# A change to a kernel

A Trainium2 kernel in Tile for eight cores. Each change is traced through the code before it is run; then its result is given, and at the end why.

## The inputs

From the reference program:

~~~python
kernel_name = 'mk_macaron_d1_jaxref_r8_aa2826'
_drawn_inputs = setup_float32
def setup_float32(seed: int=0):
    np.random.seed(seed)
    _w = jnp.asarray
    def _L0_attn_setup():
        import jax, jax.numpy as jnp
        import numpy as np
        from math import sqrt
        ROPE_BASE = 6000.0
        def _rope_tables(seq_len, rope_dim, dtype):
            inv_freq = 1.0 / ROPE_BASE ** (jnp.arange(0, rope_dim, 2, dtype=jnp.float32) / rope_dim)
            t = jnp.arange(seq_len, dtype=jnp.float32)
            freqs = jnp.outer(t, inv_freq)
            emb = jnp.concatenate([freqs, freqs], axis=-1)
            return (jnp.cos(emb).astype(dtype), jnp.sin(emb).astype(dtype))
        def _rotate_half(x):
            x1, x2 = jnp.split(x, 2, axis=-1)
            return jnp.concatenate([-x2, x1], axis=-1)
        key = jax.random.key(0)
        k1, k2, k3 = jax.random.split(key, 3)
        B, S, D = (2, 256, 128)
        H, DK = (16, 64)
        x = jax.random.normal(k1, (B, S, D), dtype=jnp.float32)
        W_qkv = jax.random.normal(k2, (3, H, DK, D), dtype=jnp.float32) * 0.02
        W_o = jax.random.normal(k3, (D, H * DK), dtype=jnp.float32) * 0.02
        return {'x': x, 'W_qkv': W_qkv, 'W_o': W_o}
    _L0_attn_in = _L0_attn_setup()
    def _L0_ffn_setup():
        import jax, jax.numpy as jnp
        import numpy as np
        B, S, D, H, DOUT, E, K = (4, 256, 128, 128, 128, 8, 2)
        key = jax.random.key(0)
        k1, k2, k3, k4 = jax.random.split(key, 4)
        x = jax.random.normal(k1, (B, S, D), dtype=jnp.float32)
        Wr = jax.random.normal(k2, (D, E), dtype=jnp.float32) * 0.02
        Wi = jax.random.normal(k3, (E, D, H), dtype=jnp.float32) * 0.02
        Wo = jax.random.normal(k4, (E, H, DOUT), dtype=jnp.float32) * 0.02
        return {'x': x, 'Wr': Wr, 'Wi': Wi, 'Wo': Wo}
    _L0_ffn_in = _L0_ffn_setup()
    _d = {'L0_attn_x': _L0_attn_in['x'], 'L0_attn_W_qkv': _L0_attn_in['W_qkv'], 'L0_attn_W_o': _L0_attn_in['W_o'], 'L0_ffn_Wr': _L0_ffn_in['Wr'], 'L0_ffn_Wi': _L0_ffn_in['Wi'], 'L0_ffn_Wo': _L0_ffn_in['Wo']}
    _x0 = _d['L0_attn_x']
    _d['L0_attn_x'] = jax.random.normal(jax.random.fold_in(jax.random.key(0), 1), (16, 512, 128), dtype=_x0.dtype)
    del _x0
    return _d
def setup_float32(seed=0):
    import zlib
    import numpy as np
    out = dict(_drawn_inputs(seed))
    spreads = {}
    factors = {'L0_attn_W_qkv': 3.395,
     'L0_attn_W_o': 3.444,
     'L0_ffn_Wr': 5.525,
     'L0_ffn_Wi': 4.832,
     'L0_ffn_Wo': 4.82}
    for name, (base, spread) in spreads.items():
        noise = np.random.default_rng([zlib.crc32(name.encode()), seed]).standard_normal(out[name].shape)
        drawn = base * np.exp(spread * noise) if base else spread * noise
        out[name] = jnp.asarray(drawn.astype(out[name].dtype))
    for name, factor in factors.items():
        out[name] = (out[name] * factor).astype(out[name].dtype)
    return out
def setup_inputs():
    return {k: jnp.asarray(v).astype(jnp.bfloat16) for k, v in setup_float32(0).items()}
~~~

## The kernel

This version passes the check below. Parts that the changes do not touch are left out, as marked.

~~~python
import ml_dtypes
import numpy as np
import concourse.bass as bass
import concourse.tile as tile
from concourse import mybir
BF = mybir.dt.bfloat16
F32 = mybir.dt.float32
ACTF = mybir.ActivationFunctionType
ALU = mybir.AluOpType
AX = mybir.AxisListType
S = 512
D = 128
H = 16
DK = 64
E = 8
B = 2
NU = 4
UT = 256
ROPE_BASE = 6000.0
HP = {'OTq', 'OMq', 'F2q', 'f2qr', 'f2qs', 'OT', 'OM', 'F2h', 'f2s', 'f2rb'}
W = (9,1,1,1,1,8,2,3)
SAFE = 1.0e-25
ENG = mybir.EngineType
KEEP = (1,0,0,0)
KEEPQ = (1,0)
def input_shard_spec():
    return {"L0_attn_x": (("core_a", "core_b", "hbm"), None, None)}
def _rope_table():
# ... lines 29 to 32 left out
    emb = np.concatenate([freqs, freqs], axis=-1)
    cos, sin = np.cos(emb).T, np.sin(emb).T.copy()
    sin[: rope_dim // 2] *= -1.0
    cos4, sin4 = np.tile(cos, (4, 1)), np.tile(sin, (4, 1))
# ... lines 37 to 41 left out
class K:
    def __init__(self, tc, ins, outs):
        self.tc, self.nc, self.ins, self.out = tc, tc.nc, ins, outs[0]
    def run(self):
        tc, nc = self.tc, self.nc
        nc.scalar.preload_act_table_set("natural_log_exp_and_others")
        with (
            tc.sbuf_pool(name="per", bufs=1) as per,
            tc.sbuf_pool(name="wk", bufs=2) as wk,
            tc.tile_pool(name="dr", bufs=1, space=bass.MemoryType.DRAM) as dr,
            tc.psum_pool(name="ps", bufs=2) as ps,
        ):
            self.per, self.wk, self.ps, self.dr = per, wk, ps, dr
            every = per.tile([128, NU, 8, 2 * D], BF, name="every")
            self.every = every
            self.flags = per.tile([128, 8, 1], F32, name="flags")
            with tc.collective(
                replica_groups=[list(range(8))],
                shared_outs=[every[:], self.flags[:]],
                sems=NU + 2,
            ) as cc:
                self.cc = cc
# ... lines 64 to 67 left out
                while n < 40:
                    k = 2 if n < 12 else 1
                    if k == 2:
                        self.Aquad(n // 8, n % 8)
                    elif n < 24:
                        self.Apair(n // 8, n % 8)
                    else:
                        self.Aq(n // 8 - 3, n % 8)
                    for i in range(n, n + k):
                        for f, *a in sched.get(i, []):
                            if f.__name__ in HP:
                                with tc.high_priority():
                                    f(*a)
                            else:
                                f(*a)
                    n += k
                self.flushA()
                self.guard()
                self.OTq(1, 1)
                self.OMq(1)
                self.F2q(1)
                c = self.ctx["F2q", 1]
                self.ffn_router(c)
                self.products(c, 0, big=False, act=4)
                self.ffn_sum(c, 0, 1)
                self.sendq(1)
                for u in range(3):
                    cc.wait_inc(cc.sems[u], 16, acquire=[every[:, u]])
# ... lines 96 to 99 left out
    def store(self):
        nc = self.nc
        for u in range(NU):
            b, hf = u // 2, u % 2
            for t in range(2):
                dst = self.out.rearrange("(r b) (h t p) d -> b h t p r d", b=B, h=2, t=2)[b, hf, t]
                nc.sync.dma_start(out=dst, in_=self.every[:, u, :, t * D : (t + 1) * D])
    def guard(self):
        nc, wk = self.nc, self.wk
        rcs = self.rcs[:].rearrange("p u m a b -> p (u m a b)")
        chk = wk.tile([128, 128], F32, name="chk", bufs=1)
        ok = wk.tile([128, 1], F32, name="ok", bufs=1)
        self.okc = wk.tile([128, 1], F32, name="okc", bufs=1)
        ones = self.per.tile([128, 128], F32, name="ones")
        nc.gpsimd.memset(ones[:], 1.0)
        nc.vector.tensor_scalar(chk[:], rcs, SAFE, None, ALU.is_ge)
        nc.vector.scalar_tensor_tensor(chk[:], rcs, 1.0 / SAFE, chk[:], ALU.is_le, ALU.mult)
        nc.vector.tensor_reduce(ok[:], chk[:], axis=AX.X, op=ALU.min)
        p = self.ps.tile([128, 1], F32, name="ok_p", tag="o", bufs=2)
        nc.tensor.matmul(p[:], ones[:], ok[:], start=True, stop=True)
        nc.vector.tensor_copy(self.okc[:], p[:])
        self.cc.remote_dma_broadcast_einops(
            self.flags[:], self.okc[:], remote_sem=self.cc.sems[NU + 1], repeat="R p f -> S p R f"
        )
        self.cc.wait_inc(self.cc.sems[NU + 1], 16, acquire=[self.flags[:]])
        tot = wk.tile([128, 1], F32, name="tot", bufs=1)
        nc.vector.reduce_sum(tot[:], self.flags[:].rearrange("p r o -> p (r o)"), axis=AX.X)
        self.toti = wk.tile([128, 1], mybir.dt.int32, name="toti", bufs=1)
        nc.vector.tensor_copy(self.toti[:], tot[:])
    def fallback(self):
        nc, tc = self.nc, self.tc
        n_ok = nc.values_load(self.toti[0:1, 0:1], min_val=0, max_val=1024)
        with tc.If(n_ok < 1024):
            for u in range(NU):
# ... lines 134 to 138 left out
                if u % 2 == 1:
                    for v in (u - 1, u):
                        self.ats[v] = self.wk.tile([128, 2, H, DK], BF, name="at", bufs=3)
# ... lines 142 to 144 left out
                        for k in range(4):
                            self.OT(v, k)
                        self.OM(v)
            with tc.collective(
                replica_groups=[list(range(8))], shared_outs=[self.every[:]], sems=NU
            ) as cc:
                self.cc = cc
                for u in range(NU):
                    self.F2h(u)
                    c = self.ctx["F2", u]
                    self.ffn_router(c)
                    for t in range(2):
                        self.products(c, t, big=False)
                    self.ffn_sum(c, 0, 2)
                    self.send(u)
                for u in range(NU):
                    cc.wait_inc(cc.sems[u], 16, acquire=[self.every[:, u]])
            self.store()
    def attend(self, u, h, qt):
        nc, wk = self.nc, self.wk
# ... lines 165 to 171 left out
                    src[u][j : j + 32, i, 0, qt * 128 : qt * 128 + 128],
                    src[2 * b + kt // 2][j : j + 32, i, 1, (kt % 2) * 128 : (kt % 2) * 128 + 128],
                    start=src is self.rot,
                    stop=src is self.nop,
                    tile_position=(j, 0),
                )
        sf = wk.tile([128, 4, 128], F32, name="sf", tag="yprod1", bufs=4)
        nc.scalar.activation(sf[:, 0:nk], s[:, 0:nk], ACTF.Copy, scale=0.125)
        nc.gpsimd.affine_select(
            sf[:, nk - 1], sf[:, nk - 1], [[-1, 128]], ALU.is_ge, -3.0e38, base=0, channel_multiplier=1
        )
        mx = wk.tile([128, 1], F32, name="fmx", bufs=2)
        nc.vector.tensor_reduce(
            mx[:], sf[:, 0:nk].rearrange("p a b -> p (a b)"), axis=AX.X, op=ALU.max
        )
        nc.vector.tensor_scalar(mx[:], mx[:], -1.0, None, ALU.mult)
        pe = wk.tile([128, 4, 128], BF, name="pe", tag="yprod2", bufs=4)
        nc.scalar.activation(pe[:, 0:nk], sf[:, 0:nk], ACTF.Exp, bias=mx[:])
        tp = self.w_ps([128, 4, 128], BF, name="ft_p")
        for kt in range(nk):
            nc.tensor.transpose(tp[:, kt], pe[:, kt], self.ident[:])
        pT = wk.tile([128, 4, 128], BF, name="pT", tag="yprod2", bufs=4)
        nc.vector.tensor_copy(pT[:, 0:nk], tp[:, 0:nk])
        o = self.ps.tile([128, DK + 1], F32, name="fo_p", tag="o", bufs=2)
        for kt in range(nk):
            nc.tensor.matmul(
                o[:], pT[:, kt], self.V[2 * b + kt // 2][:, kt % 2, h], start=kt == 0, stop=kt == nk - 1
            )
        rc = wk.tile([128, 1], F32, name="frc", bufs=2)
        nc.vector.reciprocal(rc[:], o[:, DK : DK + 1])
        nc.vector.tensor_scalar(self.ats[u][:, qt, h], o[:, 0:DK], rc[:], None, ALU.mult)
    def prologue(self):
        self.ctx = {}
        with self.tc.manual_schedule(engines={ENG.PE, ENG.Activation, ENG.DVE}):
            self.head()
    def head(self):
        nc, wk = self.nc, self.wk
        self.warm(W[0])
        xin = self.x[:].rearrange("p b t d -> p (b t) d")
        xTb = self.per.tile([128, 8, D], BF, name="xTb1")
        g = self.per.tile([128, 8, E], F32, name="g8")
        st = wk.tile([128, 8, 6], F32, name="bnst")
        mv = wk.tile([128, 8, 2], F32, name="bnmv")
        rs = self.per.tile([128, 8], F32, name="rs8")
        c = dict(nt=8, xin=xin, xTb=xTb, g=g, prods={}, xo=[x[:] for x in self.x1])
        self.ctx["F1"] = c
        cb = [None, None]
        def xt(b):
            p = self.w_ps([128, 4, D], BF, name="xT_p")
            for t in range(4 * b, 4 * b + 4):
                nc.tensor.transpose(p[:, t - 4 * b], xin[:, t], self.ident[:])
                nc.vector.bn_stats(st[:, t], xin[:, t])
            nc.scalar.copy(xTb[:, 4 * b : 4 * b + 4], p[:])
            for t in range(4 * b, 4 * b + 4):
                nc.vector.bn_aggr(mv[:, t], st[:, t])
        def logits(b):
            lp = self.ps.tile([128, 4, E], F32, name="lg_p", tag="o", bufs=2)
            for t in range(4 * b, 4 * b + 4):
                nc.tensor.matmul(lp[:, t - 4 * b], xTb[:, t], self.wrh[:], start=True, stop=False)
                nc.tensor.matmul(lp[:, t - 4 * b], xTb[:, t], self.wrl[:], start=False, stop=True)
            r = rs[:, 4 * b : 4 * b + 4]
            nc.scalar.activation(r, mv[:, 4 * b : 4 * b + 4, 1], ACTF.Ln, bias=self.eps[:])
            nc.scalar.activation(r, r, ACTF.Exp, scale=-0.5)
            lg = wk.tile([128, 4, E], F32, name="lg4")
            nc.vector.tensor_copy(lg[:], lp[:])
            cb[b] = dict(nt=4, lg=lg, rs=r, gout=g[:, 4 * b : 4 * b + 4])
        xt(0)
        self.weights_router()
# ... lines 240 to 242 left out
        wiT = self.per.tile([128, E, D], BF, name="wiT")
        for e in range(E):
            nc.tensor.matmul(p[:, e], self.wi[:, e], self.cent[:], start=True, stop=True)
        nc.scalar.copy(wiT[:, 0:4], p[:, 0:4])
        nc.scalar.copy(wiT[:, 4:8], p[:, 4:8])
        self.ffn_router(cb[0])
        xt(1)
        self.warm(W[2])
        self.wall = self.per.tile([128, E, D], BF, name="wall")
        q = self.s_ps([128, E, D], name="wall_p")
        for e in range(E):
            nc.tensor.matmul(q[:, e], wiT[:, e], self.wo[:, e], start=True, stop=True)
        nc.scalar.copy(self.wall[:, 0:4], q[:, 0:4])
        nc.scalar.copy(self.wall[:, 4:8], q[:, 4:8])
        self.warm(W[3])
        wq0 = self.transpose8(self.wq_raw[0], "wq_p")
        self.products(c, 0, big=True)
        self.products(c, 1, big=True, act=4)
        self.weights_qk(0, wq0)
        self.weights_qk(1)
        logits(1)
        self.warm(W[4])
        self.ffn_sum(c, 0, 2)
        self.warm(W[5])
        self.LTs(0)
        self.LTx(0)
        self.warm(W[6])
        self.QKa(0, 0, big=True)
        self.QKn(0, 0)
        self.weights_v()
        self.warm(W[7])
        self.ffn_router(cb[1])
        self.VV(0, 0)
        self.VV(0, 1)
    def schedule(self):
        QKa, QKn, V, relay = self.QKa, self.QKn, self.VV, self.relayout
        OT, OM, LTs, LTx = self.OT, self.OM, self.LTs, self.LTx
        c1 = self.ctx["F1"]
        d = {}
        def at(n, *steps):
            d.setdefault(n, []).extend(steps)
        def qk(u, g):
            QKa(u, g)
            QKn(u, g)
        def f1g(t):
            self.gated(c1, t)
            self.gated(c1, t + 1)
        def f1s1(t):
            self.ffn_sum(c1, t, 2)
        def f1s(t):
            self.ffn_sum2(c1, t, 2)
        def f2rb(u):
            self.ffn_router(self.ctx["F2", u])
        def f2g(u):
            for t in range(2):
                self.products(self.ctx["F2", u], t, big=False, act=4 if u == 0 else 0)
        def f2s(u):
            self.ffn_sum(self.ctx["F2", u], 0, 2)
            self.send(u)
        F2h = self.F2h
        def f1p():
            self.products(c1, 2, big=False)
            self.products(c1, 3, big=False, act=4)
        at(0, (qk, 0, 1), (f1p,), (self.bcast_gates, c1, 4))
        at(1, (qk, 0, 2), (f1s1, 2), (LTs, 1))
# ... lines 308 to 316 left out
        at(10, (qk, 2, 2))
        at(11, (qk, 2, 3), (relay, 2, 1))
        at(12, (qk, 3, 0), (OT, 0, 0), (OT, 0, 1))
        at(13, (qk, 3, 1), (relay, 3, 0), (V, 3, 0))
        at(14, (qk, 3, 2), (V, 3, 1), (OT, 0, 2), (OT, 0, 3))
        at(15, (qk, 3, 3), (relay, 3, 1), (OM, 0))
        at(16, (F2h, 0))
        at(17, (OT, 1, 0), (OT, 1, 1))
        at(18, (OT, 1, 2), (OT, 1, 3), (f2rb, 0), (OM, 1))
        at(19, (f2g, 0), (F2h, 1))
        at(20, (f2s, 0))
        at(21, (f2rb, 1))
        at(22, (f2g, 1))
        def f2qg(t):
            self.products(self.ctx["F2q", t], 0, big=False)
        def f2qs(t):
            self.ffn_sum(self.ctx["F2q", t], 0, 1)
            self.sendq(t)
        def f2qr(t):
            self.ffn_router(self.ctx["F2q", t])
        at(23, (f2s, 1))
        at(24, (OT, 2, 0), (OT, 2, 1))
        at(25, (OT, 2, 2), (OT, 2, 3), (OM, 2))
        at(26, (F2h, 2))
        at(27, (f2rb, 2))
        at(28, (f2g, 2))
        at(30, (f2s, 2))
        at(32, (self.OTq, 0, 0), (self.OTq, 0, 1), (self.OMq, 0))
        at(33, (self.F2q, 0))
        at(34, (f2qr, 0))
        at(35, (f2qg, 0))
        at(36, (f2qs, 0))
        at(38, (self.OTq, 1, 0))
        return d
    def F2q(self, q):
        nc, wk = self.nc, self.wk
        if q == 0:
            self.res[3] = wk.tile([128, 2, D], BF, name="res")
        xin = self.x2[3][:, q : q + 1]
        p = self.w_ps([128, D], name="xTq_p")
        nc.tensor.transpose(p[:], xin[:, 0], self.identf[:])
        xTb = wk.tile([128, 1, D], BF, name="xTbq")
        xTf = wk.tile([128, D], F32, name="xTfq")
        nc.scalar.copy(xTf[:], p[:])
        nc.vector.tensor_copy(xTb[:, 0], p[:])
        lp = self.w_ps([128, E], name="lgq_p")
        nc.tensor.matmul(lp[:], xTf[:], self.wrf[:], start=True, stop=True)
        mv, rs = self.stats([xin[:, 0]], 1)
        lg = wk.tile([128, 1, E], F32, name="lg1")
        nc.vector.tensor_copy(lg[:, 0], lp[:])
        self.ctx["F2q", q] = dict(
            nt=1, xin=xin, xTb=xTb, lg=lg, prods={}, rs=rs, xo=[self.res[3][:, q : q + 1]]
        )
    def F2h(self, u):
        nc, wk = self.nc, self.wk
        self.res[u] = wk.tile([128, 2, D], BF, name="res")
        xin = self.x2[u][:]
        p = self.w_ps([128, 2, D], name="xTf_p")
        for t in range(2):
            nc.tensor.transpose(p[:, t], xin[:, t], self.identf[:])
        xTb = wk.tile([128, 2, D], BF, name="xTb")
        xTf = wk.tile([128, 2, D], F32, name="xTf")
        nc.scalar.copy(xTf[:], p[:])
        nc.gpsimd.tensor_copy(xTb[:], xTf[:])
        lp = self.w_ps([128, 2, E], name="lg_p")
        for t in range(2):
            nc.tensor.matmul(lp[:, t], xTf[:, t], self.wrf[:], start=True, stop=True)
        mv, rs = self.stats([xin[:, t] for t in range(2)], 2)
        lg = wk.tile([128, 2, E], F32, name="lg2")
        nc.vector.tensor_copy(lg[:], lp[:])
        self.ctx["F2", u] = dict(
            nt=2, xin=xin, xTb=xTb, lg=lg, prods={}, rs=rs, xo=[self.res[u][:]]
        )
    def w_ps(self, shape, dt=F32, name="w"):
        return self.ps.tile(shape, dt, name=name, tag="w", bufs=2)
    def s_ps(self, shape, dt=F32, name="sb"):
        return self.ps.tile(shape, dt, name=name, tag="s", bufs=2)
    def loads(self):
        nc, per, ins = self.nc, self.per, self.ins
        self.x = per.tile([128, B, 4, D], BF, name="x")
        xin = ins["L0_attn_x"].rearrange("b (t p) d -> p b t d", p=128)
        nc.sync.dma_start(out=self.x[:, 0], in_=xin[:, 0])
        self.wr = per.tile([128, E], BF, name="wr")
        nc.sync.dma_start(out=self.wr[:], in_=ins["L0_ffn_Wr"][:, :])
        nc.sync.dma_start(out=self.x[:, 1], in_=xin[:, 1])
        self.wi = per.tile([128, E, D], BF, name="wi")
        nc.scalar.dma_start(out=self.wi[:], in_=ins["L0_ffn_Wi"].rearrange("e d h -> d e h"))
        self.wo = per.tile([128, E, D], BF, name="wo")
        nc.scalar.dma_start(out=self.wo[:], in_=ins["L0_ffn_Wo"].rearrange("e h d -> h e d"))
        self.wq_raw = [self.wk.tile([128, 8, D], BF, name="wq_raw", tag="xg", bufs=4) for _ in range(3)]
# ... lines 407 to 410 left out
        self.tab = per.tile([128, 2, 2, UT], BF, name="tab")
        nc.sync.dma_start(out=self.tab[:].rearrange("p a b c -> p (a b c)"), in_=tab[:, :])
        nc.sync.dma_start(out=self.wq_raw[2][:], in_=wq[:, 2])
        self.wout_raw = per.tile([128, 8, D], BF, name="wout_raw")
# ... lines 415 to 417 left out
        self.identf = per.tile([128, 128], F32, name="identf")
        nc.gpsimd.memset(self.identf[:], 1.0)
        nc.gpsimd.affine_select(
            self.identf[:], self.identf[:], [[1, 128]], ALU.is_equal, 0.0, base=0, channel_multiplier=-1
        )
        self.zero = per.tile([128, 512], BF, name="zero")
        nc.vector.memset(self.zero[:], 0.0)
        self.wm = self.ps.tile([128, 512], F32, name="warm_p", tag="o", bufs=2)
        self.ident = per.tile([128, 128], BF, name="ident")
        nc.vector.tensor_copy(self.ident[:], self.identf[:])
        self.cent = per.tile([128, 128], BF, name="cent")
        nc.vector.tensor_scalar(self.cent[:], self.identf[:], 1.0 / 128.0, None, ALU.subtract)
        self.x1 = [per.tile([128, 2, D], F32, name=f"x1_{u}") for u in range(NU)]
        self.x2 = [per.tile([128, 2, D], F32, name=f"x2_{u}") for u in range(NU)]
        self.rcs = per.tile([128, NU, 8, 2, 2], F32, name="rcs")
        self.eps = per.tile([128, 1], F32, name="eps")
        nc.vector.memset(self.eps[:], 1e-5)
        self.rep = per.tile([128, 8, 8], F32, name="rep")
        nc.gpsimd.memset(self.rep[:], 3.0e38)
        self.rot, self.nop = {}, {}
        self.F = [per.tile([128, 8, 2, UT], BF, name=f"F{u}") for u in range(NU)]
        self.Z = [
            [self.dr.tile([2, 128, 2, 2 * UT], BF, name=f"Z{u}_{k}") for k in range(2)]
            for u in range(NU)
        ]
        self.V = [per.tile([128, 2, H, DK + 1], BF, name=f"V{u}") for u in range(NU)]
        for u in range(NU):
            nc.gpsimd.memset(self.V[u][:, :, :, DK : DK + 1], 1.0)
        self.xT, self.xh, self.ats, self.aT, self.res, self.pend = {}, {}, {}, {}, {}, []
    def warm(self, n):
        for _ in range(n):
            self.nc.tensor.matmul(
                self.wm[:], self.zero[:, 0:128], self.zero[:], start=True, stop=True
            )
    def transpose8(self, src3, name):
        p = self.w_ps([128, 8, 128], BF, name=name)
        for i in range(8):
            self.nc.tensor.transpose(p[:, i], src3[:, i], self.ident[:])
        return p
    def weights_router(self):
        nc, per = self.nc, self.per
        p = self.w_ps([128, E], name="wr_p")
        nc.tensor.matmul(p[:], self.cent[:], self.wr[:], start=True, stop=True)
        self.wrf = per.tile([128, E], F32, name="wrf")
        nc.vector.tensor_copy(self.wrf[:], p[:])
        self.wrh = per.tile([128, E], BF, name="wrh")
        nc.vector.tensor_copy(self.wrh[:], self.wrf[:])
        self.wrl = per.tile([128, E], BF, name="wrl")
        nc.vector.tensor_tensor(self.wrl[:], self.wrf[:], self.wrh[:], ALU.subtract)
    def weights_qk(self, q, p=None):
        nc, per = self.nc, self.per
# ... lines 469 to 472 left out
        w = per.tile([128, 2, H * 32], BF, name=f"wQ{q}")
        pv = p[:].rearrange("d j (h z l) -> d z j h l", z=2, l=4)
        for z in range(2):
            nc.scalar.copy(w[:, z].rearrange("d (h l j) -> d j h l", j=8, l=4), pv[:, z])
        wP = per.tile([128, H, 2, 16], BF, name=f"wP{q}")
        wv = w[:, 0].rearrange("d (h z k) -> d h z k", h=H, z=2)
        for z in range(2):
            nc.gpsimd.tensor_copy(wP[:, :, z], wv[:, :, 1 - z])
        self.wQ.append(w)
        self.wP.append(wP)
    def weights_v(self):
        p = self.transpose8(self.wq_raw[2], "wv_p")
        self.wV = self.per.tile([128, H * DK], BF, name="wV")
        self.nc.scalar.copy(self.wV[:].rearrange("d (p j) -> d j p", j=8), p[:])
    def weights_o(self):
        p = self.transpose8(self.wout_raw, "wout_p")
        self.wOT = self.per.tile([128, 8, D], BF, name="wOT")
        self.nc.scalar.copy(self.wOT[:], p[:])
    def stats(self, xt, nt):
        nc, wk = self.nc, self.wk
        st = wk.tile([128, 8, 6], F32, name="bnst")
        mv = wk.tile([128, 8, 2], F32, name="bnmv")
        rs = wk.tile([128, 8], F32, name="rs", bufs=4)
        for t in range(nt):
            nc.vector.bn_stats(st[:, t], xt[t])
        for t in range(nt):
            nc.vector.bn_aggr(mv[:, t], st[:, t])
        nc.scalar.activation(rs[:, 0:nt], mv[:, 0:nt, 1], ACTF.Ln, bias=self.eps[:])
        nc.scalar.activation(rs[:, 0:nt], rs[:, 0:nt], ACTF.Exp, scale=-0.5)
        return mv, rs
    def ffn_router(self, c):
        nc, wk = self.nc, self.wk
        nt, lg, rs = c["nt"], c["lg"], c["rs"]
        mx = wk.tile([128, nt, 8], F32, name=f"mx{nt}")
        for t in range(nt):
            nc.vector.max(mx[:, t], lg[:, t])
        ex = wk.tile([128, nt, E], F32, name=f"ex{nt}")
        nc.vector.tensor_tensor(
            ex[:], lg[:], mx[:, :, 0:1].to_broadcast([128, nt, E]), ALU.subtract
        )
        nc.vector.tensor_tensor(
            ex[:], ex[:], rs[:, 0:nt].unsqueeze(2).to_broadcast([128, nt, E]), ALU.mult
        )
        nc.scalar.activation(ex[:], ex[:], ACTF.Exp)
        nc.vector.tensor_copy(self.rep[:, 0:nt, 0:2], mx[:, :, 0:2])
        lr = wk.tile([128, nt, E], F32, name=f"lr{nt}")
        for t in range(nt):
            nc.vector.match_replace(lr[:, t], self.rep[:, t], lg[:, t], -3.0e38)
        g = c.get("gout")
        if g is None:
            c["g"] = g = wk.tile([128, nt, E], F32, name=f"g{nt}")[:]
        nc.vector.tensor_tensor(g, lg[:], lr[:], ALU.not_equal)
        nc.vector.tensor_tensor(g, g, ex[:], ALU.mult)
        sm = wk.tile([128, nt], F32, name=f"sm{nt}")
        nc.vector.reduce_sum(sm[:], ex[:], axis=AX.X)
        nc.vector.reciprocal(sm[:], sm[:])
        nc.vector.scalar_tensor_tensor(sm[:], sm[:], 0.5, rs[:, 0:nt], ALU.mult, ALU.mult)
        nc.vector.tensor_tensor(
            g, g, sm[:].unsqueeze(2).to_broadcast([128, nt, E]), ALU.mult
        )
    def products(self, c, t, big, act=0):
        nc, wk = self.nc, self.wk
        g, xTb = c["g"], c["xTb"]
        nq = 1 if big else 2
        ne = E // nq
        outp = []
        for q in range(nq):
            y = self.s_ps([128, E, D], name="yb_p") if big else self.w_ps([128, 4, D], name="y_p")
            for z in range(ne // 4):
                e0 = q * 4 + z * 4
                nc.tensor.matmul(
                    y[:, z * 4 : z * 4 + 4].rearrange("p e d -> p (e d)"),
                    xTb[:, t],
                    self.wall[:, e0 : e0 + 4].rearrange("p e d -> p (e d)"),
                    start=True,
                    stop=True,
                )
            pr = wk.tile([128, ne, D], BF, name="yprod%d" % nq, tag="yprod%d" % nq, bufs=4)
            na = ne if (nq == 2 and q == 1 and act) else (act if nq == 1 else 0)
            for e in range(ne - na, ne):
                nc.scalar.activation(
                    pr[:, e], y[:, e], ACTF.Copy, scale=g[:, t, q * ne + e : q * ne + e + 1]
                )
            if na < ne:
                nc.vector.tensor_tensor(
                    pr[:, 0 : ne - na],
                    y[:, 0 : ne - na],
                    g[:, t, q * ne : q * ne + ne - na].unsqueeze(2).to_broadcast([128, ne - na, D]),
                    ALU.mult,
                )
            outp += [pr[:, e] for e in range(ne)]
        c["prods"][t] = outp
    def ffn_out(self, c, t0, n, o):
        xo = c["xo"][t0 // 2]
        self.nc.vector.tensor_tensor(xo[:, 0:n], c["xin"][:, t0 : t0 + n], o[:], ALU.add)
    def ffn_sum(self, c, t0, n):
        nc = self.nc
        o = self.w_ps([128, n, D], name="ffo_p")
        for t in range(n):
            for e in range(E):
                nc.tensor.matmul(
                    o[:, t], self.ident[:], c["prods"][t0 + t][e], start=e == 0, stop=e == E - 1
                )
        self.ffn_out(c, t0, n, o)
    def bcast_gates(self, c, t0=0):
        nc, wk = self.nc, self.wk
        nt = c["nt"]
        p = self.w_ps([nt * E, 128], name="gT_p")
        nc.tensor.transpose(p[:], c["g"][:].rearrange("p t e -> p (t e)"), self.identf[:])
        gT = wk.tile([nt * E, 128], BF, name=f"gT{nt}")
        nc.scalar.copy(gT[:], p[:])
        gd = self.dr.tile([nt * E, 128], BF, name="gd%d" % self.nc.next_id())
        nc.sync.dma_start(out=gd[:], in_=gT[:])
        c["gb"] = {}
        for t in range(t0, nt, 2):
            gb = wk.tile([128, 2 * E, 128], BF, name="gb")
# ... lines 589 to 597 left out
    def gated(self, c, t):
        nc, wk = self.nc, self.wk
        xg = wk.tile([128, E, 128], BF, name="xg", tag="xg", bufs=4)
        nc.vector.tensor_tensor(
            xg[:],
            c["xTb"][:, t].unsqueeze(1).to_broadcast([128, E, 128]),
            c["gb"][t],
            ALU.mult,
        )
        c["prods"][t] = xg
    def ffn_sum2(self, c, t0, n):
        nc = self.nc
        o = self.w_ps([128, n, D], name="ffo_p")
        for t in range(n):
            for e in range(E):
                nc.tensor.matmul(
                    o[:, t], c["prods"][t0 + t][:, e], self.wall[:, e], start=e == 0, stop=e == E - 1
                )
        self.ffn_out(c, t0, n, o)
    def LTs(self, u):
        nc, wk = self.nc, self.wk
        xt = [self.x1[u][:, t] for t in range(2)]
        mv, rs = self.stats(xt, 2)
        xh = wk.tile([128, 2, D], BF, name="xhb")
        for t in range(2):
            eng = nc.vector
            eng.tensor_scalar(
                xh[:, t], xt[t], mv[:, t, 0:1], rs[:, t : t + 1], ALU.subtract, ALU.mult
            )
        self.xh[u] = xh
    def LTx(self, u):
        nc, wk = self.nc, self.wk
        xh = self.xh[u]
        p = self.w_ps([128, UT], BF, name="xbT_p")
        for t in range(2):
            nc.tensor.transpose(p[:, t * 128 : t * 128 + 128], xh[:, t], self.ident[:])
        self.xT[u] = wk.tile([128, UT], BF, name="xbT")
        nc.scalar.copy(self.xT[u][:], p[:])
    def QKa(self, u, i, big=False):
        nc, wk = self.nc, self.wk
        xT = self.xT[u]
        if i == 0:
            self.rot[u] = wk.tile([128, 4, 2, UT], BF, name="rot", bufs=3)
            self.nop[u] = wk.tile([128, 4, 2, UT], BF, name="nop", bufs=3)
        pr = wk.tile([128, 2, 2, UT], BF, name="qkprod", bufs=3)
        if big:
            rb = self.s_ps([128, 2, 2, UT], name="qrb_p")
        for q in range(2):
            r = rb[:, q] if big else self.w_ps([128, 2, UT], name="qr_p")
            nc.tensor.matmul(r[:, 0], self.wQ[q][:, 0, i * 128 : i * 128 + 128], xT[:], start=True, stop=True)
            nc.tensor.matmul(
                r[:, 1],
                self.wP[q][:, i * 4 : i * 4 + 4].rearrange("p a z b -> p (a z b)"),
                xT[:],
                start=True,
                stop=True,
            )
            if not big:
# ... lines 656 to 662 left out
    def QKn(self, u, i):
        n = self.w_ps([128, 2, UT], name="qn_p")
        for q in range(2):
            self.nc.tensor.matmul(
                n[:, q], self.wQ[q][:, 1, i * 128 : i * 128 + 128], self.xT[u][:], start=True, stop=True
            )
        self.nc.scalar.copy(self.nop[u][:, i], n[:])
    def relayout(self, u, k):
        nc = self.nc
        z = self.Z[u][k]
        for rn, src in enumerate((self.rot[u], self.nop[u])):
            nc.sync.dma_start(
                out=z[:, :, rn].rearrange("g w c -> w g c"),
                in_=src[:, 2 * k : 2 * k + 2].rearrange("w g q c -> w g (q c)"),
            )
        nc.sync.dma_start(
            out=self.F[u][:, 4 * k : 4 * k + 4].rearrange("w m q c -> w m (q c)"),
            in_=z[:].rearrange("g (j w) r c -> (w r) (g j) c", j=2),
        )
    def VV(self, u, t):
        nc = self.nc
        for q in range(2):
            v = self.w_ps([128, 8, DK], name="v_p")
            nc.tensor.matmul(
                v[:].rearrange("p a b -> p (a b)"),
                self.xT[u][:, t * 128 : t * 128 + 128],
                self.wV[:, q * 512 : q * 512 + 512],
                start=True,
                stop=True,
            )
            nc.scalar.copy(self.V[u][:, t, q * 8 : q * 8 + 8, 0:DK], v[:])
    def blocks(self, u):
        b, hf = u // 2, u % 2
        if u not in self.ats:
            self.ats[u] = self.wk.tile([128, 2, H, DK], BF, name="at", bufs=3)
        out = []
        if hf == 1:
            out.append([(2 * b, 0, 0, 256, 0), (2 * b, 1, 0, 256, 256)])
        out.append([(u, 0, 0, 256, 0), (u, 1, 128, 128, 256)])
        return out
    def expS(self, s, blk):
        w = blk[-1][3] + blk[-1][4]
        pt = self.wk.tile([128, 2, 512], BF, name="pt", bufs=6)
        self.nc.scalar.activation(pt[:, :, 0:w], s[:, :, 0:w], ACTF.Exp, scale=0.125)
        return pt
    def mask(self, pt):
        dg = pt[:].rearrange("p a (c k) -> p a c k", c=2)[:, :, :, 0:128]
        self.nc.gpsimd.affine_select(
            dg, dg, [[0, 2], [0, 2], [1, 128]], ALU.is_ge, 0.0, base=0, channel_multiplier=-1
        )
# ... lines 713 to 737 left out
    def Aq(self, qt, m):
# ... lines 739 to 753 left out
        pt = self.wk.tile([128, 2, 512], BF, name="pt", bufs=6)
# ... lines 755 to 761 left out
    def flushq(self, m, pt, qt):
        nc, nk = self.nc, 3 + qt
        ob = self.ps.tile([128, 512], F32, name="o_p", tag="o", bufs=2)
# ... lines 765 to 784 left out
    def Apair(self, u, m):
        nc = self.nc
        pts = []
        for blk in self.blocks(u):
            s = self.s_ps([128, 2, 512], name="s_p")
            for ku, kt, q0, n, off in blk:
                for a in range(2):
                    nc.tensor.matmul(
# ... lines 793 to 795 left out
                        start=True,
                        stop=True,
                    )
            pts.append(self.expS(s, blk))
# ... lines 800 to 802 left out
    def flushA(self):
        for p in self.pend:
            if len(p) == 4:
                self.flushq(*p[1:])
            else:
                self.flush1(*p)
        self.pend = []
    def flush1(self, u, m, pts):
        nc, wk, ps = self.nc, self.wk, self.ps
        b, hf = u // 2, u % 2
        ob = ps.tile([128, 512], F32, name="o_p", tag="o", bufs=2)
        o = ob[:, 0 : 4 * (DK + 1)].rearrange("p (a b c) -> p a b c", a=2, b=2)
        for _ in range(KEEP[u]):
            nc.tensor.matmul(ob[:], self.zero[:, 0:128], pts[0][:, :, 0:256], start=True, stop=True)
        for qt in range(2):
            for a in range(2):
# ... lines 819 to 837 left out
    def OT(self, u, g):
        nc = self.nc
        at = self.ats[u]
        if g == 0:
            self.aT[u] = self.wk.tile([128, 8, UT], BF, name="aT")
        p = self.w_ps([128, 2, UT], BF, name="aT_p")
        for c in range(2):
            m = g * 2 + c
# ... lines 846 to 851 left out
        if u == 3 and g > 0:
            nc.scalar.copy(self.aT[u][:, g * 2 : g * 2 + 2], p[:])
        else:
            nc.vector.tensor_copy(self.aT[u][:, g * 2 : g * 2 + 2], p[:])
    def OTq(self, t, g):
        nc = self.nc
        at = self.ats[3]
        if t == 0 and g == 0:
            self.aT[3] = self.wk.tile([128, 8, UT], BF, name="aT")
        p = self.w_ps([128, 4, 128], BF, name="aT_p")
        for c in range(4):
            m = g * 4 + c
            nc.tensor.transpose(
                p[:, c], at[:, t, 2 * m : 2 * m + 2].rearrange("p a k -> p (a k)"), self.ident[:]
            )
        nc.vector.tensor_copy(self.aT[3][:, g * 4 : g * 4 + 4, t * 128 : t * 128 + 128], p[:])
    def OMq(self, t):
        nc, aT = self.nc, self.aT[3]
        o = self.w_ps([128, D], name="wo_p")
        for c in range(8):
            nc.tensor.matmul(
                o[:], aT[:, c, t * 128 : t * 128 + 128], self.wOT[:, c], start=c == 0, stop=c == 7
            )
        nc.vector.tensor_tensor(self.x2[3][:, t], self.x1[3][:, t], o[:], ALU.add)
    def OM(self, u):
        nc, aT = self.nc, self.aT[u]
        o = self.w_ps([128, 2, D], name="wo_p")
        for t in range(2):
            for c in range(8):
                nc.tensor.matmul(
                    o[:, t], aT[:, c, t * 128 : t * 128 + 128], self.wOT[:, c], start=c == 0, stop=c == 7
                )
        nc.vector.tensor_tensor(self.x2[u][:], self.x1[u][:], o[:], ALU.add)
    def sendq(self, t):
        self.cc.remote_dma_broadcast_einops(
            self.every[:, 3, :, t * D : (t + 1) * D],
            self.res[3][:, t],
            remote_sem=self.cc.sems[3 + t],
            repeat="R p f -> S p R f",
        )
    def send(self, u):
        self.cc.remote_dma_broadcast_einops(
            self.every[:, u],
            self.res[u][:].rearrange("p t d -> p (t d)"),
            remote_sem=self.cc.sems[u],
            repeat="R p f -> S p R f",
        )
def kernel(tc: tile.TileContext, ins: dict, outs: list) -> None:
    K(tc, ins, outs).run()
~~~

## The check

Each version is built for the chip and then run in the instruction-level simulator with its race detector on. The run must end, and the outputs must be finite and agree with the reference within bounds. A version can fail by a data race, a semaphore race, a deadlock, NaN or inf, wrong values, a read of memory that it has not written, or a refusal by the build. The simulator fills memory that was never written with NaN and refuses most reads of bytes that still belong to an earlier tile. Tile gives a tile its slot at its first write; tiles of one tag take their slots in the order in which the code first writes them, while other ready work may be reordered; a deadlock over slots is found when the kernel is built.

## Change 1, to the kernel above

~~~diff
--- before.py
+++ after.py
@@ -17,7 +17,7 @@
 NU = 4
 UT = 256
 ROPE_BASE = 6000.0
-HP = {'OTq', 'OMq', 'F2q', 'f2qr', 'f2qs', 'OT', 'OM', 'F2h', 'f2s', 'f2rb'}
+HP = {'x'}
 W = (9,1,1,1,1,8,2,3)
 SAFE = 1.0e-25
 ENG = mybir.EngineType
@@ -85,8 +85,8 @@
                 self.guard()
                 self.OTq(1, 1)
                 self.OMq(1)
-                self.F2q(1)
-                c = self.ctx["F2q", 1]
+                self.F2h(7, 1)
+                c = self.ctx["F2", 7]
                 self.ffn_router(c)
                 self.products(c, 0, big=False, act=4)
                 self.ffn_sum(c, 0, 1)
@@ -150,8 +150,8 @@
             ) as cc:
                 self.cc = cc
                 for u in range(NU):
-                    self.F2h(u)
-                    c = self.ctx["F2", u]
+                    self.F2h(2 * u, 2)
+                    c = self.ctx["F2", 2 * u]
                     self.ffn_router(c)
                     for t in range(2):
                         self.products(c, t, big=False)
@@ -175,7 +175,7 @@
                     stop=src is self.nop,
                     tile_position=(j, 0),
                 )
-        sf = wk.tile([128, 4, 128], F32, name="sf", tag="yprod1", bufs=4)
+        sf = wk.tile([128, 4, 128], F32, name="sf", tag="yprod1", bufs=2)
         nc.scalar.activation(sf[:, 0:nk], s[:, 0:nk], ACTF.Copy, scale=0.125)
         nc.gpsimd.affine_select(
             sf[:, nk - 1], sf[:, nk - 1], [[-1, 128]], ALU.is_ge, -3.0e38, base=0, channel_multiplier=1
@@ -185,12 +185,12 @@
             mx[:], sf[:, 0:nk].rearrange("p a b -> p (a b)"), axis=AX.X, op=ALU.max
         )
         nc.vector.tensor_scalar(mx[:], mx[:], -1.0, None, ALU.mult)
-        pe = wk.tile([128, 4, 128], BF, name="pe", tag="yprod2", bufs=4)
+        pe = wk.tile([128, 4, 128], BF, name="pe", tag="yprod2", bufs=8)
         nc.scalar.activation(pe[:, 0:nk], sf[:, 0:nk], ACTF.Exp, bias=mx[:])
         tp = self.w_ps([128, 4, 128], BF, name="ft_p")
         for kt in range(nk):
             nc.tensor.transpose(tp[:, kt], pe[:, kt], self.ident[:])
-        pT = wk.tile([128, 4, 128], BF, name="pT", tag="yprod2", bufs=4)
+        pT = wk.tile([128, 4, 128], BF, name="pT", tag="yprod2", bufs=8)
         nc.vector.tensor_copy(pT[:, 0:nk], tp[:, 0:nk])
         o = self.ps.tile([128, DK + 1], F32, name="fo_p", tag="o", bufs=2)
         for kt in range(nk):
@@ -291,14 +291,13 @@
             self.ffn_sum(c1, t, 2)
         def f1s(t):
             self.ffn_sum2(c1, t, 2)
-        def f2rb(u):
-            self.ffn_router(self.ctx["F2", u])
-        def f2g(u):
-            for t in range(2):
-                self.products(self.ctx["F2", u], t, big=False, act=4 if u == 0 else 0)
-        def f2s(u):
-            self.ffn_sum(self.ctx["F2", u], 0, 2)
-            self.send(u)
+        def f2r(t0):
+            self.ffn_router(self.ctx["F2", t0])
+        def f2p(t0, t, act=0):
+            self.products(self.ctx["F2", t0], t, big=False, act=act)
+        def f2s(t0, t, n=2):
+            self.ffn_sum(self.ctx["F2", t0], t, n)
+        send, sendq = self.send, self.sendq
         F2h = self.F2h
         def f1p():
             self.products(c1, 2, big=False)
@@ -320,73 +319,45 @@
         at(13, (qk, 3, 1), (relay, 3, 0), (V, 3, 0))
         at(14, (qk, 3, 2), (V, 3, 1), (OT, 0, 2), (OT, 0, 3))
         at(15, (qk, 3, 3), (relay, 3, 1), (OM, 0))
-        at(16, (F2h, 0))
         at(17, (OT, 1, 0), (OT, 1, 1))
-        at(18, (OT, 1, 2), (OT, 1, 3), (f2rb, 0), (OM, 1))
-        at(19, (f2g, 0), (F2h, 1))
-        at(20, (f2s, 0))
-        at(21, (f2rb, 1))
-        at(22, (f2g, 1))
-        def f2qg(t):
-            self.products(self.ctx["F2q", t], 0, big=False)
-        def f2qs(t):
-            self.ffn_sum(self.ctx["F2q", t], 0, 1)
-            self.sendq(t)
-        def f2qr(t):
-            self.ffn_router(self.ctx["F2q", t])
-        at(23, (f2s, 1))
-        at(24, (OT, 2, 0), (OT, 2, 1))
-        at(25, (OT, 2, 2), (OT, 2, 3), (OM, 2))
-        at(26, (F2h, 2))
-        at(27, (f2rb, 2))
-        at(28, (f2g, 2))
-        at(30, (f2s, 2))
+        at(18, (OT, 1, 2), (OT, 1, 3), (OM, 1))
+        at(19, (F2h, 0, 4))
+        at(20, (f2r, 0))
+        at(21, (f2p, 0, 0, 4))
+        at(22, (f2p, 0, 1, 4))
+        at(23, (f2s, 0, 0), (f2p, 0, 2, 4))
+        at(24, (send, 0), (OT, 2, 0), (OT, 2, 1))
+        at(25, (OT, 2, 2), (OT, 2, 3), (f2p, 0, 3, 4))
+        at(26, (OM, 2))
+        at(27, (f2s, 0, 2), (send, 1))
         at(32, (self.OTq, 0, 0), (self.OTq, 0, 1), (self.OMq, 0))
-        at(33, (self.F2q, 0))
-        at(34, (f2qr, 0))
-        at(35, (f2qg, 0))
-        at(36, (f2qs, 0))
-        at(38, (self.OTq, 1, 0))
+        at(33, (F2h, 4, 3))
+        at(34, (f2r, 4))
+        at(35, (f2p, 4, 0))
+        at(36, (f2p, 4, 1), (f2p, 4, 2))
+        at(37, (f2s, 4, 0), (send, 2))
+        at(38, (f2s, 4, 2, 1), (sendq, 0), (self.OTq, 1, 0))
         return d
-    def F2q(self, q):
-        nc, wk = self.nc, self.wk
-        if q == 0:
-            self.res[3] = wk.tile([128, 2, D], BF, name="res")
-        xin = self.x2[3][:, q : q + 1]
-        p = self.w_ps([128, D], name="xTq_p")
-        nc.tensor.transpose(p[:], xin[:, 0], self.identf[:])
-        xTb = wk.tile([128, 1, D], BF, name="xTbq")
-        xTf = wk.tile([128, D], F32, name="xTfq")
-        nc.scalar.copy(xTf[:], p[:])
-        nc.vector.tensor_copy(xTb[:, 0], p[:])
-        lp = self.w_ps([128, E], name="lgq_p")
-        nc.tensor.matmul(lp[:], xTf[:], self.wrf[:], start=True, stop=True)
-        mv, rs = self.stats([xin[:, 0]], 1)
-        lg = wk.tile([128, 1, E], F32, name="lg1")
-        nc.vector.tensor_copy(lg[:, 0], lp[:])
-        self.ctx["F2q", q] = dict(
-            nt=1, xin=xin, xTb=xTb, lg=lg, prods={}, rs=rs, xo=[self.res[3][:, q : q + 1]]
-        )
-    def F2h(self, u):
-        nc, wk = self.nc, self.wk
-        self.res[u] = wk.tile([128, 2, D], BF, name="res")
-        xin = self.x2[u][:]
-        p = self.w_ps([128, 2, D], name="xTf_p")
-        for t in range(2):
+    def F2h(self, t0, nt):
+        nc, wk = self.nc, self.wk
+        xin = self.x2a[:, t0 : t0 + nt]
+        p = self.w_ps([128, nt, D], name="xTf_p")
+        for t in range(nt):
             nc.tensor.transpose(p[:, t], xin[:, t], self.identf[:])
-        xTb = wk.tile([128, 2, D], BF, name="xTb")
-        xTf = wk.tile([128, 2, D], F32, name="xTf")
-        nc.scalar.copy(xTf[:], p[:])
-        nc.gpsimd.tensor_copy(xTb[:], xTf[:])
-        lp = self.w_ps([128, 2, E], name="lg_p")
-        for t in range(2):
+        xTb = wk.tile([128, 4, D], BF, name="xTb")
+        xTf = wk.tile([128, 4, D], F32, name="xTf")
+        nc.scalar.copy(xTf[:, 0:nt], p[:])
+        if nt == 1:
+            nc.vector.tensor_copy(xTb[:, 0:nt], p[:])
+        else:
+            nc.gpsimd.tensor_copy(xTb[:, 0:nt], xTf[:, 0:nt])
+        lp = self.w_ps([128, nt, E], name="lg_p")
+        for t in range(nt):
             nc.tensor.matmul(lp[:, t], xTf[:, t], self.wrf[:], start=True, stop=True)
-        mv, rs = self.stats([xin[:, t] for t in range(2)], 2)
-        lg = wk.tile([128, 2, E], F32, name="lg2")
+        mv, rs = self.stats([xin[:, t] for t in range(nt)], nt)
+        lg = wk.tile([128, nt, E], F32, name=f"lg{nt}")
         nc.vector.tensor_copy(lg[:], lp[:])
-        self.ctx["F2", u] = dict(
-            nt=2, xin=xin, xTb=xTb, lg=lg, prods={}, rs=rs, xo=[self.res[u][:]]
-        )
+        self.ctx["F2", t0] = dict(nt=nt, xin=xin, xTb=xTb, lg=lg, prods={}, rs=rs, t0=t0)
     def w_ps(self, shape, dt=F32, name="w"):
         return self.ps.tile(shape, dt, name=name, tag="w", bufs=2)
     def s_ps(self, shape, dt=F32, name="sb"):
@@ -428,7 +399,9 @@
         self.cent = per.tile([128, 128], BF, name="cent")
         nc.vector.tensor_scalar(self.cent[:], self.identf[:], 1.0 / 128.0, None, ALU.subtract)
         self.x1 = [per.tile([128, 2, D], F32, name=f"x1_{u}") for u in range(NU)]
-        self.x2 = [per.tile([128, 2, D], F32, name=f"x2_{u}") for u in range(NU)]
+        self.x2a = per.tile([128, 2 * NU, D], F32, name="x2a")
+        self.x2 = [self.x2a[:, 2 * u : 2 * u + 2] for u in range(NU)]
+        self.resa = per.tile([128, 2 * NU, D], BF, name="resa")
         self.rcs = per.tile([128, NU, 8, 2, 2], F32, name="rcs")
         self.eps = per.tile([128, 1], F32, name="eps")
         nc.vector.memset(self.eps[:], 1e-5)
@@ -547,7 +520,7 @@
                     start=True,
                     stop=True,
                 )
-            pr = wk.tile([128, ne, D], BF, name="yprod%d" % nq, tag="yprod%d" % nq, bufs=4)
+            pr = wk.tile([128, ne, D], BF, name="yprod%d" % nq, tag="yprod%d" % nq, bufs=2 if nq == 1 else 8)
             na = ne if (nq == 2 and q == 1 and act) else (act if nq == 1 else 0)
             for e in range(ne - na, ne):
                 nc.scalar.activation(
@@ -563,8 +536,11 @@
             outp += [pr[:, e] for e in range(ne)]
         c["prods"][t] = outp
     def ffn_out(self, c, t0, n, o):
-        xo = c["xo"][t0 // 2]
-        self.nc.vector.tensor_tensor(xo[:, 0:n], c["xin"][:, t0 : t0 + n], o[:], ALU.add)
+        if "xo" in c:
+            dst = c["xo"][t0 // 2][:, 0:n]
+        else:
+            dst = self.resa[:, c["t0"] + t0 : c["t0"] + t0 + n]
+        self.nc.vector.tensor_tensor(dst, c["xin"][:, t0 : t0 + n], o[:], ALU.add)
     def ffn_sum(self, c, t0, n):
         nc = self.nc
         o = self.w_ps([128, n, D], name="ffo_p")
@@ -881,18 +857,18 @@
                 nc.tensor.matmul(
                     o[:, t], aT[:, c, t * 128 : t * 128 + 128], self.wOT[:, c], start=c == 0, stop=c == 7
                 )
-        nc.vector.tensor_tensor(self.x2[u][:], self.x1[u][:], o[:], ALU.add)
+        nc.vector.tensor_tensor(self.x2[u], self.x1[u][:], o[:], ALU.add)
     def sendq(self, t):
         self.cc.remote_dma_broadcast_einops(
             self.every[:, 3, :, t * D : (t + 1) * D],
-            self.res[3][:, t],
+            self.resa[:, 6 + t],
             remote_sem=self.cc.sems[3 + t],
             repeat="R p f -> S p R f",
         )
     def send(self, u):
         self.cc.remote_dma_broadcast_einops(
             self.every[:, u],
-            self.res[u][:].rearrange("p t d -> p (t d)"),
+            self.resa[:, 2 * u : 2 * u + 2].rearrange("p t d -> p (t d)"),
             remote_sem=self.cc.sems[u],
             repeat="R p f -> S p R f",
         )
~~~

### Trace

1. Hunks, in order.
 - `HP` becomes `{'x'}`, so no scheduled step gets high priority.
 - The tail of `run` calls `F2h(7, 1)` and reads `ctx["F2", 7]`.
 - `fallback` calls `F2h(2 * u, 2)` and reads `ctx["F2", 2 * u]`.
 - Tag `yprod1` goes from 4 to 2 slots and `yprod2` from 4 to 8, in `attend` and `products`.
 - `schedule` forms one group of four tiles (t0=0) and one of three (t0=4); the tail of `run` forms the one of one (t0=7).
 - `F2q` goes away and `F2h` takes `(t0, nt)`.
 - `x2` becomes views of `x2a`; `resa` replaces the `res` tiles.
 - `ffn_out`, `OM`, `sendq` and `send` follow that naming.

2. Are the names complete? `F2h` stores `ctx["F2", t0]` for 0, 4 and 7 on the main path and for 0, 2, 4, 6 in the fallback. The readers are `f2r(0)`, `f2p(0, ..)`, `f2s(0, ..)`, the same for 4, the tail's 7, and in the fallback `ctx["F2", 2 * u]`. The new contexts have no `xo`, and `ffn_out` tests `"xo" in c`; F1 still has it. `self.x2[u]` is now an access pattern, and `OM` drops its `[:]`. `OMq` slices `[:, t]`, giving [128, 128] as before. `at` stores bound `send` and `sendq`, which have `__name__`. Every printed name resolves.

3. Is each row of `x2a` written before it is read? `F2h(0, 4)` at step 19 reads rows 0 to 3: `(OM, 0)` at 15 writes 0 and 1, `(OM, 1)` at 18 writes 2 and 3. `F2h(4, 3)` at 33 reads 4, 5, 6: `(OM, 2)` at 26 writes 4 and 5, and `(self.OMq, 0)` at 32 writes row 6. Row 7 comes from `self.OMq(1)`, just before `F2h(7, 1)`. From n=12 on `k` is 1, so no step number is skipped. Closed by `at(32, ... (self.OMq, 0))`.

4. `resa` rows. `f2s(0, 0)` writes `0 + 0 : 2`, and `send(0)` at 24 reads 0:2. `f2s(0, 2)` writes 2:4, and `send(1)` follows it in step 27. `f2s(4, 0)` writes 4:6, and `send(2)` follows. `f2s(4, 2, 1)` writes `4 + 2 : 7`, row 6, and `sendq(0)` reads `6 + 0`. The tail writes 7:8, and `sendq(1)` reads row 7. Could a later write hit a row a send still reads? On the main path each row is written once. The fallback rewrites rows, but those are recorded accesses to the same tile, which the framework orders. Closed by the row arithmetic.

5. Semaphores: sends use `sems[0]`, `sems[1]`, `sems[2]`, `sems[3 + 0]` and `sems[3 + 1]`; the guard uses `sems[NU + 1]`, index 5 of 6. Each gets one broadcast, as before. Waits on 0 to 2 for 16 are printed and acquire `every[:, u]`; the last two waits are in left-out lines of `run`. No send was lost or doubled.

6. `yprod1` with two slots. The prologue calls `products(c, 0, big=True)` and `products(c, 1, big=True, act=4)`, one [128, 8, 128] tile each, then `ffn_sum(c, 0, 2)` frees both. No third tile is needed before that, manual schedule or not. Later users are only `sf` in `attend`, consumed within its call. Two slots suffice.

7. `yprod2` with eight. `f1p` makes 4, freed by `f1s1(2)` at step 1. For t0=0, steps 21 and 22 make 4; step 23 sums them and then makes 2; step 25 makes 2 more; step 27 sums those. The peak is 8 even if sums lag. For t0=4, three calls make 6, then `f2s(4, 0)` and `f2s(4, 2, 1)` free them. The tail's 2 follow. No tile waits on a consumer placed after a ninth tile.

8. PSUM. `p` of [128, 4, 128] F32 is 2048 bytes, exactly one bank; `lp` of [128, 4, 8] is 128 bytes. Each transpose writes 128 columns inside the bank, with start groups that do not accumulate onto one another. Tag `w` has two slots: `p` is freed by `nc.scalar.copy(xTf[:, 0:nt], p[:])` (and the vector copy for nt=1), `lp` by the `lg` copy. The Trainium skill's PSUM page warns that ScalarE and VectorE on one bank and quadrant collide; for nt=1 both read `p`, and the framework serializes same-bank pairs of engines. For nt>1 GpSimd reads `xTf` in SBUF, which respects that GpSimd has no PSUM access.

9. Removing priority: could program order deadlock on slots? In program order, tag `w` tiles are all drained inside the function that makes them. `xTb` and `xTf` have two slots each: contexts 0 and 4 take them, and context 7 reuses context 0's after its last `products` at step 25. `aT` is used by u=0, 1, 2, 3 in turn; u=0's is last read by `OM` at 15, u=1's by `OM` at 18 and u=2's by `OM` at 26, before step 32. No cycle.

10. Router shapes. nt=4 gives `lg4`, `mx4`, `ex4`, `lr4`, sharing tags and shapes with the head's `nt=4` routers; `g4` is new since `gout` is absent. `rep[:, 0:nt, 0:2]` is written before `match_replace` for each t<4, and columns 2 to 7 hold the memset 3.0e38. `stats` fills `st[:, t]` for t<nt within 8. `rs` has four slots and is read by the router one step after its `F2h`. `act=4` makes `na = ne = 4` only at q=1, so ScalarE writes all four experts with `g[:, t, 4 + e]`, an F32 column per partition. Values are unchanged in meaning.

11. Space in bytes per partition. Pool `per`: `every` 16384, F 32768, V 16640, `x1` and `x2a` 8192, `resa` 2048, `wQ` 4096, `wP` 2048, eleven 2048-byte tiles (`x`, `wi`, `wo`, `tab`, `wout_raw`, `wV`, `wOT`, `xTb1`, `wiT`, `wall` make ten), so this is corrected to ten, 20480; small tiles about 3808. Sum 106464.

12. Pool `wk`: `xg` 8192, `rot` and `nop` 24576, `qkprod` 6144, `at` 12288, `pt` 12288, `aT` 8192, `yprod1` 4096, `yprod2` 8192, `gb` 8192, `xhb` and `xbT` 2048, `xTb` 2048, `xTf` 4096, `gT8` and `chk` 1024, statistics and scalars 896, router tiles 3456. Sum 105728. Together 212192, against about 208 KiB, 212992, by the Trainium skill's SBUF page. Growth is roughly 3840 bytes. The printed tiles fit with a few hundred bytes to spare; any tiles in left-out lines are unknown, so this stays the main open risk. The halving of `yprod1` pays exactly for the growth of `yprod2`.

13. Weighing. No ordering, index or slot fault is found. The riskiest new access is `F2h(4, 3)`, which spans rows from two producers, and it is closed by `(self.OMq, 0)` at step 32. The remaining doubt is a refusal for space, since the total is tight. The forecast is a pass.

Verdict before the run: it passes the check (chance of passing: 80 in 100).

### Result

The version passed the check.

## Why change 1 passed

A near version deadlocked:

~~~text
concourse.bass_interp.DeadlockException: Deadlock detected!
Tile yprod2_2093 (needed by I-2094, InstTensorTensor from kernel.py::530) is waiting for a slot of tag 'yprod2' (without tag= or offset=, a tile's tag is its name) of pool 'wk' (bufs=4); all of that tag's slots are held by yprod2_2054, yprod2_2058, yprod2_2085, yprod2_2089.
Tile ffo_p_2122 (needed by I-2123, InstMatmult from kernel.py::549) is waiting for a slot of tag 'w' of pool 'ps' (bufs=2); all of that tag's slots are held by y_p_2091, y_p_2095.
If the tiles on a line above must be live at the same time, raise bufs= for their tag or give some of them another tag.
[cut]
~~~

From that version to this one:

~~~diff
--- before.py
+++ after.py
@@ -176,5 +176,5 @@
                     tile_position=(j, 0),
                 )
-        sf = wk.tile([128, 4, 128], F32, name="sf", tag="yprod1", bufs=4)
+        sf = wk.tile([128, 4, 128], F32, name="sf", tag="yprod1", bufs=2)
         nc.scalar.activation(sf[:, 0:nk], s[:, 0:nk], ACTF.Copy, scale=0.125)
         nc.gpsimd.affine_select(
@@ -186,10 +186,10 @@
         )
         nc.vector.tensor_scalar(mx[:], mx[:], -1.0, None, ALU.mult)
-        pe = wk.tile([128, 4, 128], BF, name="pe", tag="yprod2", bufs=4)
+        pe = wk.tile([128, 4, 128], BF, name="pe", tag="yprod2", bufs=8)
         nc.scalar.activation(pe[:, 0:nk], sf[:, 0:nk], ACTF.Exp, bias=mx[:])
         tp = self.w_ps([128, 4, 128], BF, name="ft_p")
         for kt in range(nk):
             nc.tensor.transpose(tp[:, kt], pe[:, kt], self.ident[:])
-        pT = wk.tile([128, 4, 128], BF, name="pT", tag="yprod2", bufs=4)
+        pT = wk.tile([128, 4, 128], BF, name="pT", tag="yprod2", bufs=8)
         nc.vector.tensor_copy(pT[:, 0:nk], tp[:, 0:nk])
         o = self.ps.tile([128, DK + 1], F32, name="fo_p", tag="o", bufs=2)
@@ -521,5 +521,5 @@
                     stop=True,
                 )
-            pr = wk.tile([128, ne, D], BF, name="yprod%d" % nq, tag="yprod%d" % nq, bufs=4)
+            pr = wk.tile([128, ne, D], BF, name="yprod%d" % nq, tag="yprod%d" % nq, bufs=2 if nq == 1 else 8)
             na = ne if (nq == 2 and q == 1 and act) else (act if nq == 1 else 0)
             for e in range(ne - na, ne):
~~~

The place where it could most easily have broken is the three-tile group: `at(35, (f2p, 4, 0))` and `at(36, (f2p, 4, 1), (f2p, 4, 2))` precede `at(37, (f2s, 4, 0), (send, 2))`. Each `products` call with `big=False` makes two `yprod2` tiles, so six are live before their first sum. `bufs=2 if nq == 1 else 8` gives eight slots; `pe` and `pT` carry the same count.

The near version had four. Its message lists four held slots, `yprod2_2093` waiting, and both `w` slots held by `y_p_2091` and `y_p_2095`. These are the calls at 35 and 36, since nowhere else in the printed code do three `products` calls precede one `ffo_p`. `y_p_2091` cannot be drained until I-2094 gets a `yprod2` slot. The sum that would free one needs `ffo_p_2122`, which needs a `w` slot. That closes the cycle.

The rule comes from the message and the code: tiles that must live together need that many slots. The original kernel's F2 groups had at most two tiles, hence four product tiles before `f2s`. Group 0 here also sums after two calls, at 23 and 27.

`yprod1` drops to two, which the prologue's two big calls fill. That 4096-byte cut offsets the 4096 bytes added to `yprod2`.

On a chip. No chip run of this version is shown, and a pass in the simulator leaves that open.

The trace in hindsight. The forecast was right. Step 7 decided it: six tiles for t0=4 against eight slots. The near version's message bears that count out: four tiles hold slots, and two `y_p` tiles wait for two more.

Step 9 is false in "tag `w` tiles are all drained inside the function that makes them": `transpose8` returns `p` undrained, and `wq0` stays live across two big `products` calls until `weights_qk(0, wq0)`. Step 10 is false in "read by the router one step after its `F2h`" for context 7 and the fallback, where `ffn_router(c)` follows directly. Neither harms.

Steps 11 and 12 recount correctly: 106464 + 105728 = 212192, within about 208 KiB. The pass settles the doubt about space. The last two waits of step 5 rested on left-out lines.

To carry over. When tiles are regrouped so that more products precede their first sum, count the product tiles live at once against the tag's `bufs`. Check also whether the freeing matmul needs a PSUM slot held by a stalled product.
